# A change to a kernel

A Trainium2 kernel in raw Bass. Each change is traced through the code before it is run; then its result is given, and at the end why.

## The inputs

The reference program's inputs, by name, type and shape:

~~~text
L0_attn_hidden_states: float32 [4, 1024, 256]
L0_attn_Wq: float32 [256, 256]
L0_attn_bq: float32 [256]
L0_attn_Wk: float32 [256, 256]
L0_attn_bk: float32 [256]
L0_attn_Wv: float32 [256, 256]
L0_attn_bv: float32 [256]
L0_attn_Wo: float32 [256, 256]
L0_attn_bo: float32 [256]
L0_attn_emb_rel_k: float32 [1, 9, 16]
L0_attn_emb_rel_v: float32 [1, 9, 16]
L0_ffn_gate_w: float32 [256, 8]
L0_ffn_gate_b: float32 [8]
L0_ffn_w1: float32 [8, 256, 1024]
L0_ffn_w3: float32 [8, 256, 1024]
L0_ffn_w2: float32 [8, 1024, 256]
~~~

## The kernel

This version passes the check below. Parts that the changes do not touch are left out, as marked.

~~~python
import concourse.bass as bass
from concourse import mybir
from contextlib import ExitStack
F32 = mybir.dt.float32
BF16 = mybir.dt.bfloat16
F16 = mybir.dt.float16
ALU = mybir.AluOpType
ACT = mybir.ActivationFunctionType
AX = mybir.AxisListType
P = 128
NB, L, E = 4, 1024, 256
H, D = 16, 16
T = NB * L
NT = T // P
TB = L // P
KC = E // P
CH = 512
NC = T // CH
CT = CH // P
W = 4
# ... lines 21 to 29 left out
SIDE = P // 2
# ... lines 31 to 38 left out
TS = 2 * P
XE = E + 4
NS = 2 * T // TS + X - 1
# ... lines 42 to 45 left out
ST = TS // P
# ... lines 47 to 51 left out
def scratch(nc):
    def dram(name, shape, dt):
        return nc.dram_tensor(name, shape, dt, kind="Internal").ap()
    return dict(
        xn=dram("xn_rows", [T + ST * P, E], F32),
# ... lines 57 to 61 left out
        slots=dram("slot_table", [NS * TS, 4], F32),
        moe=dram("expert_sums", [T + ST * P, E], F32),
    )
def held_over(nc, ctx, stacks):
    def sb(name, shape, dt=F32):
        return ctx.enter_context(nc.sbuf_tensor(name, shape, dt))
    def sem(name):
        return ctx.enter_context(nc.semaphore(name))
# ... lines 70 to 74 left out
    rows = sb("rows", [P, 2, CT, XE])
    spare_rows = rows[:, 1].rearrange("p i e -> p (i e)")
    tab = spare_rows[:, 0:4 * NS * ST].rearrange("p (n f) -> p n f", f=4)
    cols = [spare_rows[:, (4 + i) * NS * ST:(5 + i) * NS * ST] for i in range(3)]
    ws = big[:, 0:2 * KC * F].rearrange("p (m k f) -> p m k f", m=2, k=KC)
    return dict(
        wo=big[:, 2 * KC * F:].rearrange("p (k e) -> p k e", k=KC), bob=spare_rows[:, 7 * NS * ST:7 * NS * ST + E],
        rv=spare_rows[:, 7 * NS * ST + E:7 * NS * ST + E + D], c_in=sem("c_in"),
        tab=tab, token=cols[0].bitcast(mybir.dt.int32), mine=cols[1], gate=cols[2],
        tab_in=sems("tab_in"), token_ok=sem("token_ok"),
        w2s=w2s, area=area, w_in=sems("w_in"),
        kw=big[:].rearrange("p (u e) -> p u e", u=2), ws=ws, rows=rows,
        xr=rows[:, 0].rearrange("p (u i) e -> p u i e", u=2),
# ... lines 88 to 90 left out
        up=sb("up", [P, 2, NS]), down=sb("down", [P, 2, NS]),
# ... lines 92 to 100 left out
def stores_out(nc, ctx, held):
    def sem(name):
        return ctx.enter_context(nc.semaphore(name))
    return dict(
        part=[held["area"][:, i].bitcast(F16).rearrange("p (a t) -> p a t", a=2 * KC) for i in range(PARTS)],
        vrow=held["area"][:, 2].rearrange("p (i e) -> p i e", i=CT), rows=held["rows"],
        st_xn=sem("st_xn"), st_rows=sem("st_rows"), st_v=sem("st_v"), st_pad=sem("st_pad"),
        st_part=[sem(f"st_part{i}") for i in range(PARTS)])
def load_stack(eng, dr, stacks, g, u, row, came):
    for dst, src, parts in ((stacks["qs"], dr["sq"], Q_PARTS), (stacks["ks"], dr["sk"], K_PARTS)):
# ... lines 111 to 113 left out
def gather_rows(nc, dr, xr, token, came, s, u):
    for i in range(ST):
        nc.gpsimd.indirect_dma_start(
            out=xr[:, u, i, 0:E], out_offset=None, in_=dr["xn"],
            in_offset=bass.IndirectOffsetOnAxis(ap=token[:, s * ST + i:s * ST + i + 1], axis=0)).then_inc(came[u], 16)
def load_window(eng, dr, t, qw, kw, came):
    q_v = dr["q"].rearrange("(n p) e -> n p e", p=P)
    k_v = dr["k"][0:T, :].rearrange("(n p) e -> n p e", p=P)
    eng.dma_start(qw, q_v[t]).then_inc(came, 16)
    eng.dma_start(kw, bass.AP(k_v[t].tensor, k_v[t].offset, [[E, P], [1, NM * E]])).then_inc(came, 16)
def norm_and_project(nc, c, dr, x, Wq, bq, Wk, bk, Wv, bv, rel_k, gate_w, gate_b, band, logits, size, w1, w3, wsum, stacks, stores, held):
    with ExitStack() as ctx:
# ... lines 126 to 129 left out
        def sem(name):
            return ctx.enter_context(nc.semaphore("a_" + name))
# ... lines 132 to 157 left out
        qrow, krow = (stores["rows"][:, i, :, 0:E] for i in range(2))
# ... lines 159 to 180 left out
        with nc.Block() as block:
            @block.sync
            def _(sp):
# ... lines 184 to 186 left out
                for i, src in enumerate((bq, bk)):
                    sp.dma_start(bcol[:, i, :], src.rearrange("(k p) -> p k", p=P),
                                 allow_slow_non_contiguous=True).then_inc(w_in, 16)
                    sp.dma_start(brow[:, i, :], src.rearrange("(o e) -> o e", o=1).broadcast_to([P, E])).then_inc(w_in, 16)
                sp.dma_start(bvb[:], bv.rearrange("(o e) -> o e", o=1).broadcast_to([P, E])).then_inc(w_in, 16)
# ... lines 192 to 195 left out
                sp.dma_start(gb[:], gate_b.rearrange("(o e) -> o e", o=1).broadcast_to([P, X])).then_inc(w_in, 16)
                sp.wait_ge(const_ok, 1)
                for a in (dr["k"], dr["v"]):
                    for r in (0, W + T):
                        sp.dma_start(a[r:r + W, :], zpad[:]).then_inc(st_pad, 16)
                rows_xn = dr["xn"][0:T].rearrange("(n i p) e -> n p i e", p=P, i=CT)
# ... lines 202 to 206 left out
                def put_part(n, b, u, p):
                    sp.wait_ge(part_ok[p], n + 1)
                    for a, parts in enumerate((dr["sq"], dr["sk"])):
                        for k in range(KC):
                            rows = parts[p, b, 2 * k:2 * k + 2, :, :, u * CH:(u + 1) * CH].rearrange("g h d c -> (g h d) c")
                            sp.dma_start(rows, part[p][:, a * KC + k, :]).then_inc(st_part[p], 16)
                def chunk(n, u, b):
# ... lines 214 to 216 left out
                    sp.dma_start(rows_view(dr["v"], W)[n], vrow).then_inc(st_v, 16)
                    sp.wait_ge(krow_ok, n + 1)
                    sp.dma_start(rows_view(dr["q"])[n], qrow).then_inc(st_rows, 16)
                    sp.dma_start(rows_view(dr["k"], W)[n], krow).then_inc(st_rows, 16)
                    put_part(n, b, u, 1)
                    if n == NC - 2:
                        for p in range(PARTS):
                            sp.wait_ge(st_part[p], 16 * 2 * KC * 2)
                        load_stack(sp, dr, stacks, 0, 0, 0, stacks["in1"])
# ... lines 226 to 234 left out
            def _(pool):
# ... lines 236 to 249 left out
                nc.gpsimd.tensor_tensor(rk[:], relk[:].rearrange("p (m o) -> p m o", o=1).broadcast_to([P, NM, 8]),
                                        hmask[:].rearrange("p (o h) -> p o h", o=1).broadcast_to([P, NM, 8]),
                                        ALU.mult).then_inc(const_ok, 1)
            @block.vector
            def _(dve):
                def normed(n):
# ... lines 256 to 263 left out
                    nc.vector.tensor_tensor(mv[:, 0, :], st[:, :, 1], st[:, :, 4], ALU.add)
                    nc.vector.tensor_tensor(mv[:, 1, :], st[:, :, 1], st[:, :, 4], ALU.subtract)
                    link(nc.vector.tensor_tensor(mv[:, 2, :], st[:, :, 2], st[:, :, 5], ALU.add), 2)
                    nc.vector.tensor_scalar(mv[:, 0, :], mv[:, 0, :], 0.5, None, ALU.mult)
                    nc.vector.tensor_scalar(mv[:, 2, :], mv[:, 2, :], 1.0 / E, EPS, ALU.mult, ALU.add)
                    link(nc.vector.scalar_tensor_tensor(out=mv[:, 1, :], in0=mv[:, 1, :], scalar=0.25, in1=mv[:, 1, :],
                                                        op0=ALU.mult, op1=ALU.mult), 3)
                    nc.vector.tensor_tensor(std[:], mv[:, 1, :], mv[:, 2, :], ALU.add).then_inc(var_ok, 1)
# ... lines 272 to 279 left out
                def values(n):
                    dve.wait_ge(v_ok, n + 1)
                    after(dve, st_v, 16 * n)
                    for u in range(2):
                        src = pv[:, u, :].rearrange("p (i e) -> p i e", i=2)
                        b = bvb[:].rearrange("p (o e) -> p o e", o=1).broadcast_to([P, 2, E])
                        last = nc.vector.tensor_tensor(vrow[:, 2 * u:2 * u + 2, :], src, b, ALU.add)
                    last.then_inc(v_out, 1)
                def relative(n):
                    dve.wait_ge(rel_ok, n + 1)
                    for i in range(CT):
                        o = (i % 2) * RG
                        nc.vector.tensor_tensor(logits[:, n * CT + i, :], pv[:, i // 2, o + RELW:o + RG], gb[:], ALU.add)
                        src = pv[:, i // 2, o:o + RELW].rearrange("p (c m h) -> p c m h", c=2, m=NM)
                        for k in range(KC):
                            last = nc.vector.tensor_tensor(
                                band[:, n * CT + i, :, k * 8:(k + 1) * 8], src[:, k, :, :],
                                c["edge"][:, n * CT + i, :].rearrange("p (m o) -> p m o", o=1).broadcast_to([P, NM, 8]),
                                ALU.add)
                    last.then_inc(rel_out, 1)
                def chunk(n, u, b):
# ... lines 301 to 305 left out
                    for a in range(2):
                        rows = slice(a * KC, (a + 1) * KC)
                        last = nc.vector.scalar_tensor_tensor(out=part[1][:, rows, :], in0=qkT[:, rows, :], scalar=size[:, a:a + 1],
                                                              in1=part[0][:, rows, :], op0=ALU.mult, op1=ALU.subtract)
                    last.then_inc(part_ok[1], 1)
                    relative(n)
                def sizes():
                    steps = [0]
                    def then(ins):
                        steps[0] += 1
                        ins.then_inc(size_ok, 1)
                        dve.wait_ge(size_ok, steps[0])
                    dve.wait_ge(square_ok, 2)
                    dve.wait_ge(norm_ok, 1)
                    then(nc.vector.scalar_tensor_tensor(out=bound[:], in0=pv[:, 0, :].rearrange("p (a e) -> p a e", a=2),
                                                        scalar=float(E), in1=bound[:], op0=ALU.mult, op1=ALU.add))
# ... lines 322 to 324 left out
                    then(nc.vector.scalar_tensor_tensor(out=most[:, 3:4], in0=most[:, 1:2], scalar=2.0, in1=most[:, 2:3],
                                                        op0=ALU.mult, op1=ALU.add))
# ... lines 327 to 334 left out
                    nc.vector.tensor_scalar(size[:, 2:3], size[:, 2:3], float(D) ** -0.5, None, ALU.mult).then_inc(most_ok, 1)
# ... lines 336 to 340 left out
            def _(act):
# ... lines 342 to 349 left out
                def chunk(n, u, b):
# ... lines 351 to 363 left out
                    for a in range(2):
                        rows = slice(a * KC, (a + 1) * KC)
                        last = nc.scalar.activation(part[0][:, rows, :], qkT[:, rows, :], ACT.Copy, scale=size[:, a:a + 1])
# ... lines 367 to 460 left out
class Route:
    def __init__(self, nc, ctx, logits, dst, meta, spare, table, iota_e, slot_expert):
        def sb(name, shape, dt=F32):
            return ctx.enter_context(nc.sbuf_tensor("r_" + name, shape, dt))
        def sem(name):
            return ctx.enter_context(nc.semaphore("r_" + name))
        I32 = mybir.dt.int32
        self.nc, self.logits, self.dst, self.meta, self.spare = nc, logits, dst, meta, spare
        self.table, self.iota_e, self.slot_expert = table, iota_e, slot_expert
        self.iota_k = sb("iota_k", [P, T // TS])
        self.iota_s = sb("iota_s", [P, NS])
        self.iota_i = sb("iota_i", [P, NS], I32)
# ... lines 473 to 478 left out
        self.first = sb("first", [P, 2, NT])
# ... lines 480 to 486 left out
        self.over = sb("over", [P, X, T // TS])
        self.slots = sb("slots", [P, X])
# ... lines 489 to 492 left out
        self.where = sb("where", [P, 2, NT])
        self.past = sb("past", [P, NS, X])
# ... lines 495 to 498 left out
    def constants(self, pool):
        nc = self.nc
        count = [0]
        def then(ins):
            count[0] += 1
            ins.then_inc(self.made, 1)
            pool.wait_ge(self.made, count[0])
        then(nc.gpsimd.iota(self.iota_i[:], [[1, NS]], base=0, channel_multiplier=0))
        then(nc.gpsimd.memset(self.tri[:], 1.0))
        then(nc.gpsimd.memset(self.ones[:], 1.0))
        then(nc.gpsimd.affine_select(out=self.tri[:], in_=self.tri[:], compare_op=ALU.is_gt, fill=0.0, base=0,
                                     pattern=[[1, P]], channel_multiplier=-1))
# ... lines 511 to 514 left out
        then(nc.gpsimd.tensor_copy(self.spare[:], self.iota_t[:, NT:NT + 1]))
# ... lines 516 to 527 left out
    def choose(self, dve):
        nc = self.nc
        iota_e, first, hot, rest, scan, ends = self.iota_e, self.first, self.hot, self.rest, self.scan, self.ends
        place, meta, eg, m, slot_expert = self.place, self.meta, self.eg, self.m, self.slot_expert
        def then(ins):
            self.steps += 1
            ins.then_inc(self.chain, 1)
            dve.wait_ge(self.chain, self.steps)
        def over_x(a):
            return a.rearrange("p (n o) -> p n o", o=1).broadcast_to([P, NT, X])
        def over_n(a):
            return a.rearrange("p (o e) -> p o e", o=1).broadcast_to([P, NT, X])
        dve.wait_ge(self.made, self.CONST)
        then(nc.vector.tensor_scalar(self.iota_k[:], self.iota_i[:, 0:T // TS], float(TS), None, ALU.mult))
        for k, src in ((0, self.logits), (1, rest)):
            then(nc.vector.tensor_reduce(m[:, k, :], src[:], AX.X, ALU.max))
            then(nc.vector.tensor_tensor(self.eq, src[:], over_x(m[:, k, :]), ALU.is_equal))
            then(nc.vector.scalar_tensor_tensor(out=self.cand, in0=self.eq, scalar=-float(X), in1=over_n(iota_e[:]),
                                                op0=ALU.mult, op1=ALU.add))
            then(nc.vector.tensor_reduce(first[:, k, :], self.cand, AX.X, ALU.min))
            then(nc.vector.tensor_scalar_add(first[:, k, :], first[:, k, :], float(X)))
            then(nc.vector.tensor_tensor(hot[:, k], over_n(iota_e[:]), over_x(first[:, k, :]), ALU.is_equal))
            if k == 0:
                then(nc.vector.scalar_tensor_tensor(out=rest[:], in0=hot[:, 0], scalar=FAR, in1=self.logits[:],
                                                    op0=ALU.mult, op1=ALU.add))
        nc.vector.tensor_tensor(self.chosen[:], hot[:, 0], hot[:, 1], ALU.add).then_inc(self.chosen_ok, 1)
        nc.vector.tensor_tensor(self.gap[:], m[:, 1, :], m[:, 0, :], ALU.subtract).then_inc(self.gap_ok, 1)
    def settle(self, dve):
        nc = self.nc
        iota_e, first, hot, rest, scan, ends = self.iota_e, self.first, self.hot, self.rest, self.scan, self.ends
        place, meta, eg, m, slot_expert = self.place, self.meta, self.eg, self.m, self.slot_expert
        def then(ins):
            self.steps += 1
            ins.then_inc(self.chain, 1)
        def over_x(a):
            return a.rearrange("p (n o) -> p n o", o=1).broadcast_to([P, NT, X])
        def over_n(a):
            return a.rearrange("p (o e) -> p o e", o=1).broadcast_to([P, NT, X])
        KMAX = T // TS
        dve.wait_ge(self.eg_ok, 1)
        then(nc.vector.tensor_scalar_add(self.sg[:], eg[:], 1.0))
        yield
        then(nc.vector.tensor_copy(meta[:, :, 3], first[:, 0, :]))
        yield
        then(nc.vector.reciprocal(rest[:, :, 0], self.sg[:]))
        yield
        then(nc.vector.tensor_tensor(meta[:, :, 1], eg[:], rest[:, :, 0], ALU.mult))
        yield
        then(nc.vector.tensor_tensor(meta[:, :, 2], rest[:, :, 0], meta[:, :, 1], ALU.subtract))
        yield
        dve.wait_ge(self.count_ok, 1)
        total = self.counts[:, 1]
        then(nc.vector.tensor_copy(scan[:, 0], total))
        yield
        a, step = 0, 1
        while step < NT:
            then(nc.vector.tensor_copy(scan[:, 1 - a, 0:step, :], scan[:, a, 0:step, :]))
            yield
            then(nc.vector.tensor_tensor(scan[:, 1 - a, step:, :], scan[:, a, step:, :], scan[:, a, 0:NT - step, :], ALU.add))
            yield
            a, step = 1 - a, 2 * step
        then(nc.vector.tensor_tensor(self.over[:], scan[:, a, NT - 1, :].rearrange("p (e o) -> p e o", o=1).broadcast_to([P, X, KMAX]),
                                     self.iota_k[:].rearrange("p (o k) -> p o k", o=1).broadcast_to([P, X, KMAX]), ALU.is_gt))
        yield
        then(nc.vector.tensor_reduce(self.slots[:], self.over[:], AX.X, ALU.add))
        yield
        then(nc.vector.tensor_copy(ends[:, 0, :], self.slots[:]))
        yield
        b, step = 0, 1
        while step < X:
            then(nc.vector.tensor_copy(ends[:, 1 - b, 0:step], ends[:, b, 0:step]))
            yield
            then(nc.vector.tensor_tensor(ends[:, 1 - b, step:], ends[:, b, step:], ends[:, b, 0:X - step], ALU.add))
            yield
            b, step = 1 - b, 2 * step
        then(nc.vector.tensor_tensor(self.start[:], ends[:, b, :], self.slots[:], ALU.subtract))
        yield
        then(nc.vector.tensor_scalar(self.start[:], self.start[:], float(TS), None, ALU.mult))
        yield
        then(nc.vector.tensor_tensor(place[:], scan[:, a], total, ALU.subtract))
        yield
        then(nc.vector.tensor_tensor(place[:], place[:], self.counts[:, 0], ALU.add))
        yield
        then(nc.vector.tensor_tensor(place[:], place[:], over_n(self.start[:]), ALU.add))
        yield
        for k in range(2):
            then(nc.vector.tensor_tensor(self.pick[:, k], hot[:, k], place[:], ALU.mult))
            yield
            then(nc.vector.tensor_reduce(self.where[:, k, :], self.pick[:, k], AX.X, ALU.add))
            yield
        then(nc.vector.tensor_tensor(self.past[:], self.iota_s[:].rearrange("p (s o) -> p s o", o=1).broadcast_to([P, NS, X]),
                                     ends[:, b, :].rearrange("p (o e) -> p o e", o=1).broadcast_to([P, NS, X]), ALU.is_ge))
        yield
        then(nc.vector.tensor_reduce(slot_expert[:], self.past[:], AX.X, ALU.add))
        yield
        then(nc.vector.tensor_scalar_min(slot_expert[:], slot_expert[:], float(X - 1)))
# ... lines 624 to 629 stand in the diff
    X1 = TB * HG
    FOLDS = 4
    MLEAD = 9
    AHEAD = 46
    LEADS = [AHEAD - XS] + [min(12 + 2 * (g - 1), 20) for g in range(1, NG)]
    TURN0, TURN1 = 22, 59
    HALF = X1 // 2
    FIRST_ROWS = 2 * MROWS * HG
    COUNT_AT, SETTLE_AT = 1, 2
    NEAR_AT, BATCH = 4, 3
    B1, B2, BP = 2, 3, 4
    SUMS = 5
    SPREAD_AT = 26
    N_SUMS = -(-(NT + ST) // SUMS)
    with ExitStack() as ctx:
        def sb(name, shape, dt=F32):
            return ctx.enter_context(nc.sbuf_tensor("t_" + name, shape, dt))
        def ps(name, shape, dt=F32):
            return ctx.enter_context(nc.psum_tensor("t_" + name, shape, dt))
        def sem(name):
            return ctx.enter_context(nc.semaphore("t_" + name))
        def sems(name):
            return [sem(f"{name}{i}") for i in range(2)]
        qs, ks, in1, in2 = stacks["qs"], stacks["ks"], stacks["in1"], stacks["in2"]
        lows, highs = slice(0, ROWS), slice(SIDE, STACK + ROWS)
        vx = sb("vx", [P, 2, TB, HG * VW])
        vv = held["area"][:, 0].rearrange("p (u i v) -> p u i v", u=2, v=HG * D)
        pr = sb("pr", [P, BP, HG, CH])
        mx = sb("mx", [P, HG, TB])
        seen = held["area"][:, 3].bitcast(BF16).rearrange("p (u l) -> p u l", u=2)
        mparts = sb("mparts", [P, 4, HG, TB], F16)
        mt = sb("mt", [2 * HG * TB, P], F16)
        ot = sb("ot", [P, CH])
        zero = sb("zero", [P, ST, XE])
        tab, token, tab_in, token_ok = (held[n] for n in ("tab", "token", "tab_in", "token_ok"))
        CHUNK = 8 * ST
        qw = stores["vrow"][:, 0:2, :]
# ... lines 667 to 673 stand in the diff
        s1 = ps("s1", [P, B1, L])
        s2 = ps("s2", [P, B2, CH])
        po = ps("po", [P, CH])
        vin, pad_ok, vx_ok = sems("vin"), sem("pad_ok"), sem("vx_ok")
        zeros_ok = sem("zeros_ok")
        s1_ok, mx_ok, chain, mparts_ok, mt_ps_ok, mt_ok, m_in = (
            sem("s1_ok"), sem("mx_ok"), sem("chain"), sem("mparts_ok"), sem("mt_ps_ok"), sem("mt_ok"), sem("m_in"))
        s2_ok, exp_ok, pv_ok, ot_ok, otT_ok, oa_ok = (
            sem("s2_ok"), sem("exp_ok"), sem("pv_ok"), sem("ot_ok"), sem("otT_ok"), sem("oa_ok"))
        N_STACK = 2 * ROWS // D
        ws, wh, wl, xr, xh, xl, up, down = (held[n] for n in ("ws", "wh", "wl", "xr", "xh", "xl", "up", "down"))
        x_in, ws_in, xt_ps, xt_ok, xl_ok, wh_ok, wl_ok = (
            held[n] for n in ("x_in", "ws_in", "xt_ps", "xt_ok", "xl_ok", "wh_ok", "wl_ok"))
        w2s, w_in = held["w2s"], held["w_in"]
        ones = sb("ones", [2 * X, P])
        diag = sb("diag", [2 * X, 2 * X])
        wmax = sb("wmax", [2 * X, 1])
        bound = sb("bound", [P, 2, X])
        slot_is = sb("slot_is", [P, NS, X])
        picked = sb("picked", [P, NS, X])
        slot_bound = sb("slot_bound", [P, 2, NS])
        ones_ok, wt_ok, wb_ok, setup, up_ok, near_ok = (
            sem("ones_ok"), sem("wt_ok"), sem("wb_ok"), sem("setup"), sem("up_ok"), sem("near_ok"))
        W_TURN, B_TURN, X_TURN = 6, 14, 24
        vd = dr["v"][W:W + T, :].rearrange("(b i p) (g v) -> b g p i v", p=P, i=TB, v=HG * D)
        def turn(u, n):
            return (u * XS + n) % B2
        def freed(g, u, n):
            return g * XS + n - 2 + (1 if u == 0 and n < 2 else 0)
        def value_turn(k):
            half, i = k // TB, k % TB
            return half * TB * HG + max(3 * i + 11, HG * (i + 1) + 2)
        def first_passed(g, n):
            if g == 0 and n < TURN0:
                return XS + LEADS[0] + -(-(2 - LEADS[0]) * (n + 1) // TURN0)
            if g == 0:
                return XS + 2 + min(-(-XS * (n + 1 - TURN0) // (TURN1 - TURN0)),
                                    XS + max(0, -(-(LEADS[1] - 2) * (n + 1 - TURN1) // (XS - TURN1))))
            more = LEADS[min(g + 1, NG - 1)]
            return min(NG * XS, XS * (g + 1) + LEADS[g] + -(-(XS + more - LEADS[g]) * (n + 1) // XS))
        def rows_turn(g):
            return XS - MLEAD if g else TURN1
        def rows_tile(g, half=1):
            if g == 0:
                return (first_passed(0, TURN0) + 1) // 2
            return (first_passed(g - 1, rows_turn(g - 1)) + 1) // 2
        def tile_of(n):
            return n // CT % HG, n // HALF * CT + n % CT
        def far_pieces(tile, half):
            pieces = []
            for r in range(2):
                first = tile * P + r * SIDE - W
                a, b = max(first, half * CH), min(first + SIDE + 2 * W, half * CH + CH)
                if a < b:
                    pieces.append((r, a - half * CH, b - a, a - (tile * P - W)))
            return pieces
        route = Route(nc, ctx, logits, dst, meta, spare, table, iota_e, slot_expert)
        with nc.Block() as block:
            @block.sync
            def _(sp):
                def load1(g, u):
                    load_stack(sp, dr, stacks, g, u, 0, in1)
                def load_values(b, gg, u):
                    sp.dma_start(vv[:, u], vd[b, gg]).then_inc(vin[u], 16)
                def load2(g, b, gg, u):
                    load_values(b, gg, u)
                    load_stack(sp, dr, stacks, g, u, STACK, in2)
                def half_maximum(u, half):
                    sp.wait_ge(mt_ok, half + 1)
                    for j in range(MROWS):
                        for h in range(HG):
                            row = (j * HG + h) * TB + half * CT
                            sp.dma_start(qs[SIDE + j:SIDE + j + 1, u, h, half * CH:(half + 1) * CH].rearrange("o (i t) -> o i t", t=P),
                                         mt[row:row + CT, :]).then_inc(m_in, 16)
                def maximum(g, u):
                    sp.wait_ge(mt_ok, g + 2)
# ... lines 750 to 756 stand in the diff
                for p in range(PARTS):
                    sp.wait_ge(stores["st_part"][p], 16 * 2 * KC * NC)
                load_values(0, 0, 0)
                half_maximum(0, 0)
                load2(1, 0, 1, 1)
                def step(g, b2, g2, u, more1=True, more2=True):
                    maximum(g + 1, 1 - u)
                    if more1:
                        sp.wait_ge(s1_ok, X1 * (g + 2))
                        load1(g + 3, 1 - u)
                    if more2:
                        sp.wait_ge(pv_ok, 2 * TB * (g + 1))
                        load2(g + 2, b2, g2, u)
                sp.wait_ge(s1_ok, X1)
                load1(2, 0)
# ... lines 772 to 779 stand in the diff
                for r in range(NB - 2):
                    for v in range(4):
                        step(4 * r + 2 + v, r + 1, v, v % 2)
                        piece = slice((4 * r + v) * SUMS, min((4 * r + v + 1) * SUMS, NT + ST))
                        if piece.start < NT + ST:
                            sp.dma_start(sums[:, piece], zero[:, 0:1, 0:E].broadcast_to(
                                [P, piece.stop - piece.start, E])).then_inc(sums_out, 16)
                step(10, 3, 0, 0)
                step(11, 3, 1, 1)
                step(12, 3, 2, 0)
                step(13, 3, 3, 1, more1=False)
                step(14, 0, 0, 0, more1=False, more2=False)
                sp.wait_ge(sums_out, 16 * N_SUMS)
                def expert(s):
                    return sp.value_load(table[0:1, s:s + 1], min_val=0, max_val=X - 1)
                def load_split(s, m):
                    sp.dma_start(ws[:, m], (w1, w3)[m][expert(s)].rearrange("(k p) f -> p k f", p=P)).then_inc(ws_in[m], 16)
                def load_second(s):
                    sp.dma_start(w2s[:, s], w2[expert(s)].rearrange("(k p) f -> p k f", p=P)).then_inc(w_in[s], 16)
                sp.wait_ge(band_ok, NT)
# ... lines 800 to 806 stand in the diff
                sp.wait_ge(vx_ok, NG)
                load_second(0)
                load_second(1)
                c_in, rv = held["c_in"], held["rv"]
                sp.dma_start(held["wo"], Wo.rearrange("(k p) e -> p k e", p=P)).then_inc(c_in, 16)
                sp.dma_start(held["bob"], bo.rearrange("(o e) -> o e", o=1).broadcast_to([P, E])).then_inc(c_in, 16)
                for m in range(NM):
                    r = m * (H // 2)
                    sp.dma_start(rv[r:r + H // 2, :], rel_v[0, m:m + 1, :].broadcast_to([H // 2, D])).then_inc(c_in, 16)
                for m in range(2):
                    sp.wait_ge(wl_ok, NPC * (m + 1))
                    load_split(1, m)
            @block.gpsimd
            def _(pool):
                nc.gpsimd.memset(vx[:], 0.0).then_inc(pad_ok, 1)
                pool.wait_ge(pad_ok, 1)
                nc.gpsimd.memset(vx[:].rearrange("p u i (h v) -> p (u i h) v", v=VW)[:, :, D:D + 1], 1.0).then_inc(pad_ok, 1)
                route.constants(pool)
                nc.gpsimd.memset(zero[:], 0.0).then_inc(zero_ok, 1)
                pool.wait_ge(zero_ok, 1)
                nc.gpsimd.tensor_copy(zero[:, 0, E:E + 1], spare[:])
                nc.gpsimd.tensor_scalar(zero[:, 1, E:E + 1], spare[:], float(P), None, ALU.add).then_inc(zero_ok, 1)
                def products(t, u, k):
                    pool.wait_ge(win_in[u], 32 * (k + 1))
                    held = kw[:, u, :].rearrange("p (m e) -> p m e", m=NM)
                    nc.gpsimd.tensor_tensor(held, held, qw[:, u:u + 1, :].broadcast_to([P, NM, E]), ALU.mult).then_inc(mul_ok, 1)
                def fold(t, u):
                    terms = kw[:, u, :].rearrange("p (q d) -> p q d", d=D)
                    pool.wait_ge(mul_ok, t + 1)
                    for f in range(FOLDS):
                        w = D >> (f + 1)
                        if f < FOLDS - 1:
                            nc.gpsimd.tensor_tensor(terms[:, :, 0:w], terms[:, :, 0:w], terms[:, :, w:2 * w],
                                                    ALU.add).then_inc(fold_ok, 1)
                            pool.wait_ge(fold_ok, (FOLDS - 1) * t + f + 1)
                        else:
                            nc.gpsimd.tensor_tensor(dot[:, u, :].rearrange("p (q o) -> p q o", o=1), terms[:, :, 0:w],
                                                    terms[:, :, w:2 * w], ALU.add).then_inc(sum_ok, 1)
                    pool.wait_ge(sum_ok, t + 1)
                def add_to_band(t, u):
                    scores = band[:, t, :, :].rearrange("p m h -> p (m h)")
                    nc.gpsimd.tensor_tensor(scores, scores, dot[:, u, :], ALU.add).then_inc(band_ok, 1)
# ... lines 849 to 860 stand in the diff
                pool.wait_ge(route.dst_ok, 1)
                for t in range(NT):
                    if t % BATCH == 0:
                        pool.wait_ge(mparts_ok, NEAR_AT + 2 + t // BATCH)
                    products(t, t % 2, t // 2)
                    fold(t, t % 2)
                    if t < NT - 2:
                        load_window(pool, dr, t + 2, qw[:, t % 2, :], kw[:, t % 2, :], win_in[t % 2])
                    add_to_band(t, t % 2)
                    if t % BATCH == BATCH - 1 or t == NT - 1:
                        for r in range(t // BATCH * BATCH, t + 1):
                            send(r)
                for i, part in enumerate((slice(0, CHUNK), slice(CHUNK, NS * ST))):
                    pool.wait_ge(tab_in[i], 16)
                    nc.gpsimd.tensor_copy(token[:, part], tab[:, part, 0]).then_inc(token_ok, 1)
                    pool.wait_ge(token_ok, i + 1)
                    if i == 0:
                        for n in range(2):
                            gather_rows(nc, dr, xr, token, x_in, n, n)
                nc.gpsimd.memset(ones[:], 1.0).then_inc(ones_ok, 1)
                pool.wait_ge(up_ok, 1)
                pool.wait_ge(pv_ok, 2 * TB * (NG - 1))
                for n in range(2 * NPC):
                    m, k, cols = n // NPC, n % NPC // 2, slice(n % 2 * (F // 2), (n % 2 + 1) * (F // 2))
                    pool.wait_ge(ws_in[m], 16)
                    nc.gpsimd.tensor_scalar(wh[:, 0, m, k, cols], ws[:, m, k, cols], up[:, m, 0:1], None, ALU.mult).then_inc(wh_ok, 1)
            @block.tensor
            def _(pe):
                def pass1(at):
                    tile, half = at // 2, at % 2
                    g, u, buf = tile // X1, tile // X1 % 2, tile % B1
                    h, i = tile_of(tile % X1)
                    if half == 0:
                        if tile % X1 == 0:
                            pe.wait_ge(in1[u], 16 * N_STACK * (g // 2 + 1))
                        for behind in (g - 1, g):
                            if behind >= 0 and tile == rows_tile(behind):
                                pe.wait_ge(mt_ok, behind + 2)
                        after(pe, mx_ok, tile - B1 + 1)
                    last = nc.tensor.matmul(s1[:, buf, half * CH:(half + 1) * CH], qs[lows, u, h, i * P:(i + 1) * P],
                                            ks[lows, u, h, half * CH:(half + 1) * CH], start=True, stop=True, tile_position=(0, 0))
                    if half == 1:
                        last.then_inc(s1_ok, 1)
                def pass2(g, u, n):
                    half, i, h, bank = n // (TB * HG), n // HG % TB, n % HG, turn(u, n)
                    after(pe, exp_ok, freed(g, u, n))
                    far = far_pieces(i, half)
                    last = nc.tensor.matmul(s2[:, bank, :], ks[highs, u, h, i * P:(i + 1) * P],
                                            qs[highs, u, h, half * CH:(half + 1) * CH],
                                            start=True, stop=not far, tile_position=(SIDE, 0))
                    for x, (r, a, m, j) in enumerate(far):
                        last = nc.tensor.matmul(s2[:, bank, a:a + m], c["eye"][SIDE:P, r, :], c["far"][SIDE:P, r, j:j + m],
                                                start=False, stop=(x == len(far) - 1), tile_position=(SIDE, 0))
                    last.then_inc(s2_ok, 1)
                def values(g, u, k, part):
                    half, i = k // TB, k % TB
                    cols = slice(part * (CH // 2), (part + 1) * (CH // 2))
                    if part == 0:
                        pe.wait_ge(exp_ok, g * XS + HG * (k + 1))
                        if i == 0:
                            after(pe, oa_ok, 2 * g + half)
                    for h in range(HG):
                        last = nc.tensor.matmul(po[h * VW:(h + 1) * VW, cols], vx[:, u, i, h * VW:(h + 1) * VW],
# ... lines 924 to 946 left out
                def first_slot(n):
# ... lines 948 to 956 left out
                    if n == X_TURN:
                        pe.wait_ge(x_in[0], 16 * ST)
                        for j in range(KC):
                            for i in range(ST):
# ... lines 961 to 1005 left out
            def _(dve):
# ... lines 1007 to 1009 left out
                def maxima(b, v):
                    g, u = NG // NB * b + v, v % 2
                    def parts(s, before):
# ... lines 1013 to 1018 left out
                        nc.vector.tensor_tensor(neg_v[:, b, v, :, s], mparts[:, 0, :, s], mparts[:, 1, :, s], ALU.add).then_inc(mparts_ok, 1)
                    for n in range(X1):
# ... lines 1021 to 1023 left out
                        nc.vector.tensor_tensor_reduce(
                            out=seen[:, buf, :], in0=s1[:, buf, :], in1=c["hide"][:, (TB - 1 - row) * P:(TB - 1 - row) * P + L],
                            scale=1.0, scalar=LOW, op0=ALU.add, op1=ALU.max, accum_out=mx[:, h, row:row + 1]).then_inc(mx_ok, 1)
# ... lines 1027 to 1046 left out
                def then(ins):
                    steps[0] += 1
                    ins.then_inc(tail_ok, 1)
                    dve.wait_ge(tail_ok, steps[0])
                def set_up():
                    done = [0]
                    def then(ins):
                        done[0] += 1
                        ins.then_inc(setup, 1)
                        dve.wait_ge(setup, done[0])
# ... lines 1057 to 1059 left out
                    then(nc.vector.tensor_tensor(slot_is[:], iota_e[:].rearrange("p (o e) -> p o e", o=1).broadcast_to([P, NS, X]),
                                                 slot_expert[:].rearrange("p (s o) -> p s o", o=1).broadcast_to([P, NS, X]),
# ... lines 1062 to 1064 left out
                    for m in range(2):
                        then(nc.vector.tensor_tensor(picked[:], slot_is[:],
                                                     bound[:, m:m + 1, :].broadcast_to([P, NS, X]), ALU.mult))
                        then(nc.vector.tensor_reduce(slot_bound[:, m, :], picked[:], AX.X, ALU.add))
# ... lines 1069 to 1072 left out
                def take_share(tiles, heads):
                    rows = oa[:, tiles, heads, :]
                    share = neg[:, tiles, heads].rearrange("p n (h o) -> p n h o", o=1)
                    nc.vector.tensor_tensor(rows, rows, share.broadcast_to(list(rows.shape)), ALU.mult)
# ... lines 1077 to 1084 left out
                nc.vector.tensor_tensor(band[:], band[:], bmax[:].rearrange("p n (o h) -> p n o h", o=1).broadcast_to(
                    [P, NT, NM, H]), ALU.add).then_inc(near_ok, 1)
# ... lines 1087 to 1178 left out
def finish_and_experts(nc, c, dr, held, x, Wo, bo, rel_v, band, oa, w1, w3, w2, table, slot_expert, out):
    with ExitStack() as ctx:
# ... lines 1181 to 1184 left out
        def sem(name):
            return ctx.enter_context(nc.semaphore("e_" + name))
# ... lines 1187 to 1192 left out
        tab, token, mine, gate, tab_in, token_ok = (held[n] for n in ("tab", "token", "mine", "gate", "tab_in", "token_ok"))
        sg = sb("sg", [P, 2, TS])
        hT = sb("hT", [P, FC, TS])
        y = sb("y", [P, 2, ST, E])
        px = ps("px", [P, KC, TS])
        pa = ps("pa", [P, PA, 2, TS])
        py = ps("py", [P, ST, CH])
# ... lines 1200 to 1206 left out
        R = NM * HH
# ... lines 1208 to 1224 left out
        on = sb("on", [P, 2, E])
# ... lines 1226 to 1237 left out
        sums_v, out_v = (a.rearrange("(n p i) e -> n p (i e)", p=P, i=CT) for a in (dr["moe"][0:T, :], out))
        def windows(n):
            v = dr["v"][0:T, :].rearrange("(n p) e -> n p e", p=P)[n]
            return bass.AP(v.tensor, v.offset, [[E, P], [1, NM * E]])
        def slots(eng, body):
            for s in range(NS):
# ... lines 1244 to 1250 left out
        with nc.Block() as block:
            @block.sync
            def _(sp):
# ... lines 1254 to 1260 left out
                def slot(s, u, k, tiles=True):
                    if not isinstance(s, int) or 0 < s < NS - 1:
                        sp.wait_ge(y_ps, s)
                        load(s + 1, 1 - u)
                    if not isinstance(s, int) or s < NS - 2:
                        load_split(s + 2, 0)
                        load_split(s + 2, 1)
                slots(sp, slot)
                sp.wait_ge(r_out, 16 * NT)
                sp.wait_ge(y_out[0], 32 * ((NS + 1) // 2))
                sp.wait_ge(y_out[1], 32 * (NS // 2))
# ... lines 1272 to 1275 left out
            def _(pool):
                def put(s, u, k):
# ... lines 1278 to 1281 left out
                    for i in range(ST):
                        nc.gpsimd.indirect_dma_start(
                            out=dr["moe"], out_offset=bass.IndirectOffsetOnAxis(ap=token[:, s * ST + i:s * ST + i + 1], axis=0),
                            in_=y[:, u, i, :], in_offset=None, compute_op=ALU.add).then_inc(y_out[u], 16)
                def add_rows(t, u, k):
                    pool.wait_ge(res_ok, t + 1)
                    pool.wait_ge(y_out[u], 32 * (k + 1))
                    nc.gpsimd.indirect_dma_start(
                        out=dr["moe"], out_offset=bass.IndirectOffsetOnAxis(ap=rows_at[:, t:t + 1], axis=0),
                        in_=res[:, u, :], in_offset=None, compute_op=ALU.add).then_inc(r_out, 16)
# ... lines 1292 to 1294 left out
                def products(t, u, k):
                    pool.wait_ge(v_in[u], 32 * (k + 1))
                    after(pool, res_ok, t - 1)
                    nc.gpsimd.tensor_tensor(xb[:, u, :], xt[:, u, :], bob, ALU.add)
                    after(pool, on_ok, t - 1)
                    for k in range(2):
                        cols = slice(k * P, (k + 1) * P)
                        nc.gpsimd.tensor_tensor(
                            prod[:, u, :, cols].rearrange("p m (h d) -> p m h d", d=D),
                            vs[:, u, :, cols].rearrange("p m (h d) -> p m h d", d=D),
                            e[:, u, k * R:(k + 1) * R].rearrange("p (m h o) -> p m h o", h=HH, o=1).broadcast_to([P, NM, HH, D]),
# ... lines 1306 to 1309 left out
                def slot(s, u, k, tiles=True):
                    tiles = tiles and not (isinstance(s, int) and s >= TSLOTS)
                    if 0 < s < NS - 1:
                        pool.wait_ge(xt_ps, s)
                        gather_rows(nc, dr, xr, token, x_in, s + 1, 1 - u)
# ... lines 1315 to 1330 left out
                for s in range(NS):
                    slot(s, s % 2, s // 2, tiles=s < TSLOTS)
                put(NS - 1, (NS - 1) % 2, (NS - 1) // 2)
                pool.wait_ge(y_out[0], 32 * ((NS + 1) // 2))
                pool.wait_ge(y_out[1], 32 * (NS // 2))
            @block.tensor
            def _(pe):
                def columns(s, u, k):
                    pe.wait_ge(x_in[u], 16 * ST * (k + 1))
                    after(pe, xl_ok, s)
                    for j in range(KC):
                        for i in range(ST):
# ... lines 1343 to 1353 left out
                def outputs(s, u, f):
# ... lines 1355 to 1357 left out
                    for i in range(ST):
# ... lines 1359 to 1391 left out
                def slot(s, u, k, tiles=True):
                    first, final = isinstance(s, int) and s == 0, isinstance(s, int) and s == NS - 1
                    pe.wait_ge(xl_ok, s + 1)
                    pe.wait_ge(wl_ok, 2 * NPC * (s + 1))
                    for f in range(FC):
# ... lines 1397 to 1401 left out
                        elif not first:
# ... lines 1403 to 1410 left out
                slots(pe, slot)
            @block.scalar
            def _(act):
# ... lines 1414 to 1423 left out
                def keep_outputs(s, u, k):
# ... lines 1425 to 1427 left out
                    for i in range(ST):
                        last = nc.scalar.activation(y[:, u, i], py[:, i, 0:E], ACT.Copy, scale=gate[:, s * ST + i:s * ST + i + 1])
# ... lines 1430 to 1440 left out
                def slot(s, u, k, tiles=True):
                    first, final = isinstance(s, int) and s == 0, isinstance(s, int) and s == NS - 1
                    for f in range(FC):
# ... lines 1444 to 1452 left out
                        if f == LAG - 1 and not first:
# ... lines 1454 to 1459 left out
                slots(act, slot)
            @block.vector
            def _(dve):
# ... lines 1463 to 1467 left out
                def totals(t, j):
                    dve.wait_ge(e_ok, t + 1)
                    link(nc.vector.tensor_reduce(es[:].rearrange("p (k h) -> p k h", k=2), e[:, j, :].rearrange("p (k m h) -> p k h m", k=2, h=HH),
                                             AX.X, ALU.add))
                    linked(t, 1)
                    link(nc.vector.tensor_tensor(z[:], es[:], oa[:, t, :, D], ALU.add))
                    linked(t, 2)
                    link(nc.vector.reciprocal(rz[:], z[:]))
                def window_sum(t, j, part):
                    dve.wait_ge(prod_ok, 2 * t + part + 1)
                    cols = slice(part * P, (part + 1) * P)
                    link(nc.vector.tensor_reduce(o1[:, cols], prod[:, j, :, cols].rearrange("p m e -> p e m"), AX.X, ALU.add))
                def rows(t, j):
                    linked(t, 5)
                    link(nc.vector.tensor_tensor(o2[:].rearrange("p (h d) -> p h d", d=D), o1[:].rearrange("p (h d) -> p h d", d=D),
                                                 oa[:, t, :, 0:D], ALU.add))
# ... lines 1484 to 1486 left out
                    link(nc.vector.tensor_tensor(o3[:], o2[:], prow[:, 0, :], ALU.add))
                    linked(t, 7)
                    after(dve, on_ps_ok, t - 1)
                    nc.vector.tensor_tensor(on[:, j, :].rearrange("p (h d) -> p h d", d=D),
                                            o3[:].rearrange("p (h d) -> p h d", d=D),
                                            rz[:].rearrange("p (h o) -> p h o", o=1).broadcast_to([P, H, D]),
                                            ALU.mult).then_inc(on_ok, 1)
                def result(t, j):
                    dve.wait_ge(att_ok, t + 1)
                    after(dve, r_out, 16 * (t - 1))
                    nc.vector.tensor_tensor(res[:, j, :], prow[:, 1, :], xb[:, j, :], ALU.add).then_inc(res_ok, 1)
# ... lines 1498 to 1507 left out
                def gates():
                    for i in range(2):
                        dve.wait_ge(tab_in[i], 16)
                    nc.vector.tensor_tensor(
                        mine.rearrange("p (s i) -> p s i", i=ST), tab[:, :, 3].rearrange("p (s i) -> p s i", i=ST),
                        slot_expert[:].rearrange("p (s o) -> p s o", o=1).broadcast_to([P, NS, ST]), ALU.is_equal).then_inc(row_ok, 1)
                    dve.wait_ge(row_ok, 1)
                    nc.vector.tensor_tensor(mine, mine, tab[:, :, 2], ALU.mult).then_inc(row_ok, 1)
                    dve.wait_ge(row_ok, 2)
                    nc.vector.tensor_tensor(gate, mine, tab[:, :, 1], ALU.add).then_inc(gate_ok, 1)
                def relative_rows():
                    dve.wait_ge(set_ok, 2)
                    nc.vector.tensor_reduce(hsel[:], pick[:], AX.X, ALU.add).then_inc(rvm_ok, 1)
                    dve.wait_ge(rvm_ok, 1)
                    dve.wait_ge(c_in, 16 * (2 + NM))
                    last = nc.vector.tensor_tensor(
                        rvm[:], rv[0:R, :].rearrange("p (o d) -> p o d", o=1).broadcast_to([R, HH, D]),
                        hsel[0:R, :].rearrange("p (h o) -> p h o", o=1).broadcast_to([R, HH, D]), ALU.mult)
                    last.then_inc(rvm_ok, 1)
                def slot(s, u, k, tiles=True):
                    first, final = isinstance(s, int) and s == 0, isinstance(s, int) and s == NS - 1
                    for f in range(FC):
                        if f == 2 and first:
                            gates()
                        if f == 4 and first:
# ... lines 1533 to 1541 left out
                        stages(s, u, f, tiles, {
                            3: [(result, 1), (totals, 0)], 4: [(lambda t, j: window_sum(t, j, 0), 0)],
                            5: [(lambda t, j: window_sum(t, j, 1), 0)], 7: [(rows, 0)]})
                slots(dve, slot)
def constants(nc, c):
    with ExitStack() as ctx:
        made = ctx.enter_context(nc.semaphore("const_made"))
        with nc.Block() as block:
            @block.gpsimd
            def _(pool):
                count = [0]
                def then(ins):
                    count[0] += 1
                    ins.then_inc(made, 1)
                    pool.wait_ge(made, count[0])
# ... lines 1557 to 1574 left out
                first = c["edge"][:].rearrange("p (b i) m -> p b i m", i=TB)[:, :, 0, :]
                final = c["edge"][:].rearrange("p (b i) m -> p b i m", i=TB)[:, :, TB - 1, :]
                then(nc.gpsimd.affine_select(out=first, in_=first, compare_op=ALU.is_ge, fill=FAR, base=-W,
# ... lines 1578 to 1580 left out
def build(nc, x, Wq, bq, Wk, bk, Wv, bv, Wo, bo, rel_k, rel_v, gate_w, gate_b, w1, w3, w2, out, stages=9):
    with ExitStack() as ctx:
# ... lines 1583 to 1588 left out
        dr = scratch(nc)
# ... lines 1590 to 1593 left out
        spare = sb("spare", [P, 1])
        size = sb("size", [P, 3])
        table = sb("table", [1, NS], mybir.dt.int32)
        slot_expert = sb("slot_expert", [P, NS])
# ... lines 1598 to 1601 left out
        with ExitStack() as early:
# ... lines 1603 to 1611 left out
            norm_and_project(nc, c, dr, x, Wq, bq, Wk, bk, Wv, bv, rel_k, gate_w, gate_b, band, logits, size, w1, w3, wsum, stacks, stores, held)
            if stages < 2: return
            if stages == 2: return
            attention(nc, c, dr, stacks, stores, held, band, bmax, neg, oa, logits, dst, meta, spare, table, iota_e, slot_expert, wsum, w1, w3, w2, Wo, bo, rel_v)
            if stages < 4: return
        finish_and_experts(nc, c, dr, held, x, Wo, bo, rel_v, band, oa, w1, w3, w2, table, slot_expert, out)
# ... lines 1618 to 1634 left out
~~~

## The check

Each version is built for the chip and then run in the instruction-level simulator with its race detector on. The run must end, and the outputs must be finite and agree with the reference within bounds. A version can fail by a data race, a semaphore race, a deadlock, NaN or inf, wrong values, a read of memory that it has not written, or a refusal by the build. The simulator fills memory that was never written with NaN and refuses most reads of bytes that still belong to an earlier tile. The race detector takes semaphore waits and drains, with what follows from them, as order. Queue order serves between TensorE's matmuls and transposes, except in the row-tile case below; on another engine it does not order a compute instruction's write after an earlier compute instruction's read, whatever the distance. It also counts as data races, when nothing orders them, two engines on one PSUM bank and 32-partition quadrant, reads included; two matmuls from different row tiles of one tiling mode into one bank and quadrant; and two Pool instructions in which different Q7 cores both read or both write the same 16 partitions, the cores being counted from each operand's start partition. A wait on an engine's compute instruction covers its earlier compute instructions. Most reads of SBUF or PSUM bytes last written under another tensor's name are refused, padding included.

## Change 1, to the kernel above

~~~diff
--- before.py
+++ after.py
@@ -624,6 +624,18 @@
         yield
         then(nc.vector.tensor_copy(self.table[:], slot_expert[0:1, :]))
         yield
+        tile, rows = self.first, NS * ST
+        then(nc.vector.tensor_scalar(tile[:], self.where[:], (1 - P) / 2, 1.0 / P, ALU.add, ALU.mult))
+        yield
+        then(nc.vector.tensor_scalar(tile[:], tile[:], 3.0 * 2.0 ** 22, None, ALU.add))
+        yield
+        then(nc.vector.tensor_scalar(tile[:], tile[:], -3.0 * 2.0 ** 22, None, ALU.add))
+        yield
+        then(nc.vector.tensor_scalar(self.where[:], self.where[:], float(rows), None, ALU.mult))
+        yield
+        then(nc.vector.scalar_tensor_tensor(out=self.where[:], in0=tile[:], scalar=1.0 - P * rows, in1=self.where[:],
+                                            op0=ALU.mult, op1=ALU.add))
+        yield
         nc.vector.tensor_copy(self.dst[:], self.where[:].rearrange("p k n -> p n k")).then_inc(self.dst_ok, 1)
 def attention(nc, c, dr, stacks, stores, held, band, bmax, neg, oa, logits, dst, meta, spare, table, iota_e, slot_expert, wsum, w1, w3, w2, Wo, bo, rel_v):
     XS = 2 * TB * HG
@@ -667,7 +679,7 @@
         kw = held["kw"]
         dot = sb("dot", [P, 2, NM * H])
         sent, zero_ok, zero_out = sem("sent"), sem("zero_ok"), sem("zero_out")
-        sums_out = sem("sums_out")
+        sums_out, empty_ok = sem("sums_out"), sem("empty_ok")
         win_in = sems("win_in")
         mul_ok, sum_ok, band_ok, fold_ok = sem("mul_ok"), sem("sum_ok"), sem("band_ok"), sem("fold_ok")
         tail_ok, share_ok = sem("tail_ok"), sem("share_ok")
@@ -750,7 +762,7 @@
                     for j in range(MROWS):
                         sp.dma_start(qs[SIDE + j:SIDE + j + 1, u].rearrange("o h (i t) -> o (h i) t", t=P),
                                      mt[j * X1:(j + 1) * X1, :]).then_inc(m_in, 16)
-                zeros = dr["slots"].rearrange("(r i p) f -> i p r f", p=P, i=ST)
+                slots_v = dr["slots"].rearrange("(p n) f -> p n f", p=P)
                 load_stack(sp, dr, stacks, 0, 0, STACK, in2)
                 load_stack(sp, dr, stacks, 1, 1, 0, in1)
                 sp.wait_ge(stores["st_v"], 16 * NC)
@@ -772,8 +784,8 @@
                 half_maximum(0, 1)
                 step(0, 0, 2, 0)
                 sp.wait_ge(zero_ok, 2)
-                for i in range(ST):
-                    sp.dma_start(zeros[i], zero[:, i:i + 1, E:XE].broadcast_to([P, NS, XE - E])).then_inc(zero_out, 16)
+                sp.wait_ge(empty_ok, 3)
+                sp.dma_start(slots_v, tab).then_inc(zero_out, 16)
                 sp.dma_start(dr["xn"][T:T + ST * P].rearrange("(i p) e -> p i e", p=P), zero[:, :, 0:E]).then_inc(zero_out, 16)
                 step(1, 0, 3, 1)
                 sums = dr["moe"].rearrange("(n p) e -> p n e", p=P)
@@ -800,7 +812,6 @@
                 load_split(0, 0)
                 load_split(0, 1)
                 sp.wait_ge(sent, 32 * NT)
-                slots_v = dr["slots"].rearrange("(n p) f -> p n f", p=P)
                 for i, part in enumerate((slice(0, CHUNK), slice(CHUNK, NS * ST))):
                     sp.dma_start(tab[:, part], slots_v[:, part]).then_inc(tab_in[i], 16)
                 sp.wait_ge(mx_ok, NG * X1)
@@ -849,12 +860,17 @@
                     pool.wait_ge(band_ok, t + 1)
                 def send(t):
                     if t == 0:
-                        pool.wait_ge(zero_out, 16 * (ST + 1))
+                        pool.wait_ge(zero_out, 32)
                     for k in range(2):
                         nc.gpsimd.indirect_dma_start(
                             out=dr["slots"], out_offset=bass.IndirectOffsetOnAxis(ap=dst[:, t, k:k + 1], axis=0),
                             in_=meta[:, t, :], in_offset=None).then_inc(sent, 16)
                 pool.wait_ge(stores["st_rows"], 32 * NC)
+                nc.gpsimd.memset(tab, 0.0).then_inc(empty_ok, 1)
+                pool.wait_ge(empty_ok, 1)
+                empty = tab.rearrange("p (s i) f -> p s i f", i=ST)
+                for i in range(ST):
+                    nc.gpsimd.tensor_scalar(empty[:, :, i, 0], spare[:].broadcast_to([P, NS]), float(P * i), None, ALU.add).then_inc(empty_ok, 1)
                 pool.wait_ge(stores["st_v"], 16 * NC)
                 for t in range(2):
                     load_window(pool, dr, t, qw[:, t, :], kw[:, t, :], win_in[t])
~~~

### Trace

1. The diff, hunk by hunk.
- `settle`: five more DVE steps after the `table` copy. They use `self.first` as scratch `tile`, rewrite `self.where` in place, and so change `dst`.
- New semaphore `empty_ok`.
- `zeros` goes. `slots_v` is defined early in SP's function as `"(p n) f -> p n f"`.
- The ST stores from `zero` become one store `sp.dma_start(slots_v, tab)` behind `empty_ok >= 3`.
- The later `slots_v` with `"(n p) f"` goes, so the table loads now use the new view.
- Pool: `send` waits `zero_out` 32, and `memset` plus ST `tensor_scalar` fill `tab`.

2. Does the new index arithmetic give the row that the new view reads? Write `where` = n·128 + p with rows = NS·ST. The first step gives (where − 63.5)/128 = n + (p − 63.5)/128. For p = 0 that is n − 0.496, and for p = 127 it is n + 0.496. All of these are exact in fp32, with no tie.

Adding 3·2^22 = 12582912 lands where the fp32 spacing is 1, even for n = 0, since 12582911.504 is still above 2^23. It therefore rounds to 12582912 + n. The store to `first` is fp32 and the subtraction is a separate instruction, so `tile` = n.

Next, where·rows + n·(1 − 128·rows) = p·rows + n. First row: 0. Row n = 1, p = 0: 128·rows + 1 − 128·rows = 1. Last row: 127·rows + rows − 1 = 128·rows − 1, which is NS·TS − 1 because TS = ST·P. That is inside `slot_table`.

3. Are the products exact? X is in an unprinted line. `spare_rows` holds CT·XE = 4·260 = 1040 floats and must carry 7·rows + E + D, so rows ≤ 109. Then where·rows < 128·109·109 = 1,520,768, below 2^24. The other product is at most 109 times about 13951, also below 2^24. Conversion into `dst` sees whole numbers.

4. Who else needs `first` after it is overwritten? Printed readers are `choose`, for `hot`, and the second settle step `tensor_copy(meta[:, :, 3], first[:, 0, :])`. Both come dozens of chained steps earlier. `first` and `where` are both `[P, 2, NT]` F32 under their own `sb` names, so shapes agree and every byte has been written before.

5. Same-engine order inside the added steps: the Vector page of the Trainium skill warns that program order does not make a read after write safe on that engine. `then` in `settle` only increments `chain`, so the wait sits in the unprinted code that drives the generator. What does the printed code demand of it? `reciprocal(rest[:, :, 0], ...)`, `yield`, then `tensor_tensor(meta[:, :, 1], eg[:], rest[:, :, 0], ...)` is an adjacent dependency, as are the `scan` copies and sums. A wait per yield is thus already needed. The new pairs have the same form: add to `tile`, read `tile`; write `where`, read it in the `dst` copy. Each has one `yield` between.

Whether the driver advances a fixed number of times cannot be read, since those lines are left out. Nothing printed bounds it.

6. Could the later `dst_ok` block someone? Pool waits `route.dst_ok` before its tile loop. SP's `expert(s)` reads `table` after `band_ok >= NT`, which Pool reaches only after `dst_ok`, itself after the `table` copy. DVE's settle waits only on `eg_ok`, `count_ok` and its chain. No cycle shows.

7. Fill of `tab`. It is a view of `rows[:, 1]`, which held `krow`. Is that region free? Phase A stores it with `sp.dma_start(rows_view(dr["k"], W)[n], krow).then_inc(st_rows, 16)` after `krow_ok`. Pool's memset follows `pool.wait_ge(stores["st_rows"], 32 * NC)`. Two stores per chunk at 16 each make exactly 32·NC, so the wait is a full count. The tensor name is `rows` throughout. `xr` uses `rows[:, 0]`, which is disjoint; `token`, `mine`, `gate`, `bob` and `rv` lie past 4·rows floats.

8. Pool against Pool: the GPSIMD page warns that consecutive Pool instructions do not order the cores. `pool.wait_ge(empty_ok, 1)` follows the memset. The two `tensor_scalar` (i = 0, 1, with ST = 2) write interleaved, disjoint words. All start at partition 0, so each core keeps its own 16 partitions.

The operand `spare[:].broadcast_to([P, NS])` matches `empty[:, :, i, 0]`, shape `[P, NS]`. Everything is SBUF fp32, legal for Pool. `spare` was written in `route.constants` through `then`, which waits. Column 0 gets spare + 128·i and columns 1 to 3 get 0, the same values that `zero[:, i, E:XE]` supplied.

9. `empty_ok` ends at 1 + 2 = 3, and SP waits 3. Pool reaches this with no wait on SP's attention work beyond `st_rows`, a phase A store. SP's `wait_ge(empty_ok, 3)` therefore opens.

10. `zero_out`: one store of `tab` and one of the `xn` tail, 16 each, total 32; `send` waits 32, the full count of both. Had the old 48 stayed it would hang, but the line is changed. The scatters into `slots` thus follow the landed fill. No other printed wait on `zero_out` exists.

11. The reload `sp.dma_start(tab[:, part], slots_v[:, part])` overwrites `tab`. Is it ordered after the store that reads `tab`? SP waits `sent >= 32 * NT`; each increment comes from a scatter issued after Pool passed `zero_out >= 32`. That orders it after the store's read, the Pool fills, and all scatters to DRAM. NT tiles times two scatters times 16 is 32·NT.

12. Layout at the consumers: `tab[p, n]` now loads row p·rows + n, which holds the token whose `where` was n·128 + p. `token[:, s * ST + i]` and `gate` see what the old view gave. Fill and reload share one view, so empty slots also match. Both DMA operands are `[P, rows, 4]`, with partitions in dim 0.

13. Names: `slots_v` is defined in SP's function before both uses, and no printed use of `zeros` remains. One semaphore is added; the total in use cannot be formed from the printed lines. No SBUF is added.

14. Forecast. No fault appears in the printed lines. The riskiest access is the early write of `tab` over the old `krow` bytes with its reload later, closed by `pool.wait_ge(stores["st_rows"], 32 * NC)` and by `sent` behind `pool.wait_ge(zero_out, 32)`. The residual doubt is the hidden driver of `settle`, which must carry five more yields. A pass is expected.

Verdict before the run: it passes the check (chance of passing: 87 in 100).

### Result

The version passed the check. It also gave the right result on a Trainium2 chip.

## Why change 1 passed

A near version failed with a data race:

~~~text
RaceCondition: Single-core race (core 0)
WRITE(slot_table) without proper synchronization with prior op WRITE(slot_table) that updates t_sent to 32, but this WRITE only waited on t_sent >= 0. Both are SDMA packets (numbered per (queue, engine) ring, over the whole run, in the order their producers registered them): prior is packet #11 on SWDGE queue 0 (qPoolDynamic) engine 2; current is packet #12 on SWDGE queue 0 (qPoolDynamic) engine 6: different SDMA engines of one queue, and nothing but a waited semaphore orders packets across engines. Remedy: wait the earlier DMA's semaphore before issuing the later one, or keep every packet of  [cut]
[cut]
~~~

From that version to this one:

~~~diff
--- before.py
+++ after.py
@@ -628,7 +628,7 @@
         then(nc.vector.tensor_scalar(tile[:], self.where[:], (1 - P) / 2, 1.0 / P, ALU.add, ALU.mult))
         yield
-        then(nc.vector.tensor_scalar(tile[:], tile[:], 2.0 ** 23, None, ALU.add))
-        yield
-        then(nc.vector.tensor_scalar(tile[:], tile[:], -2.0 ** 23, None, ALU.add))
+        then(nc.vector.tensor_scalar(tile[:], tile[:], 3.0 * 2.0 ** 22, None, ALU.add))
+        yield
+        then(nc.vector.tensor_scalar(tile[:], tile[:], -3.0 * 2.0 ** 22, None, ALU.add))
         yield
         then(nc.vector.tensor_scalar(self.where[:], self.where[:], float(rows), None, ALU.mult))
~~~

The row number rests on rounding (`where` − 63.5)/128 to the tile n. Adding `3.0 * 2.0 ** 22` = 12582912 keeps the sum between 2^23 and 2^24, where fp32 values lie 1 apart. For n = 0, p = 0 the sum 12582911.504 becomes 12582912, so `tile` is 0 and every place keeps its own row p·rows + n.

The near version added `2.0 ** 23`. For n = 0 and p below 64 the sum falls under 2^23, where values lie 0.5 apart. With p from 0 to 31 the offset runs from −0.496 to −0.254, which rounds to −0.5. The last step then gives p·rows − 0.5·(1 − 128·rows) = (64 + p)·rows − 0.5. Converted to a whole number, by a rounding that is not printed, this is (64 + p)·rows or one less: a row belonging to another place.

Two scatters in `send` can then write one row of `slot_table`. They are issued with no wait on `sent` between them, which is sound only while all rows differ. The message reports two such writes on different SDMA engines with `t_sent` unwaited; this pair is likely, since no row is named. That only a waited semaphore orders them comes from the message and the DMA page of the Trainium skill.

The trace in hindsight. The forecast was right. Step 2 decided it: it worked n = 0, p = 0 and found the sum "still above 2^23", the property that the near version lacks. Step 14 ranked the reuse of `tab` as the riskiest access, while the near failure lay in the rounding closed by step 2. Step 11 counted the scatters but did not say that they need distinct rows among themselves; the mapping of step 2 supplies that. Step 5 rested on the left-out driver of `settle` and step 13 on an unknown semaphore total; the pass settles the driver and the total for this build.

To carry over. When a change rounds by adding and subtracting a large constant to form scatter indices, test the smallest input below zero: a sum that drops under 2^23 keeps halves, and scatters issued without waits then meet on one row.
